# A change to a kernel

A Trainium2 kernel in raw Bass. Each change is traced through the code before it is run; then its result is given, and at the end why.

## The inputs

The reference program's inputs, by name, type and shape:

~~~text
x: float32 [4, 512, 256]
ctx_1024: float32 [4, 1601, 256]
mask_SxS2_ik0: int32 [512, 1601]
g_xattn: float32 [1]
g_ffn: float32 [1]
L0_xattn_Wq: float32 [256, 256]
L0_xattn_bq: float32 [256]
L0_xattn_Wk: float32 [256, 256]
L0_xattn_bk: float32 [256]
L0_xattn_Wv: float32 [256, 256]
L0_xattn_bv: float32 [256]
L0_xattn_Wo: float32 [256, 256]
L0_xattn_bo: float32 [256]
L0_ffn_W1: float32 [1024, 256]
L0_ffn_b1: float32 [1024]
L0_ffn_W2: float32 [256, 1024]
L0_ffn_b2: float32 [256]
~~~

## The kernel

This version passes the check below. Parts that the changes do not touch are left out, as marked.

~~~python
from contextlib import ExitStack
import concourse.bass as bass
from concourse import mybir
F32 = mybir.dt.float32
F32R = mybir.dt.float32r
BF16 = mybir.dt.bfloat16
I32 = mybir.dt.int32
ALU = mybir.AluOpType
ACT = mybir.ActivationFunctionType
AX = mybir.AxisListType
P = 128
BATCH, TOK, D = 4, 512, 256
KEYS = 1601
FF = 1024
TT = TOK // P
DC = D // P
# ... lines 17 to 19 left out
FT = FF // P
NCH = 4
CW = -(-KEYS2 // NCH)
CW += CW % 2
CSTART = [0] + [KEYS2 - (NCH - 1 - c) * (CW - 2) - (CW - 2) for c in range(1, NCH)]
CEND = CSTART[1:] + [KEYS2]
NS = TT * NCH
AHEAD = 6
HALF = 2 * 4 * P
EPS = 1e-5
SCALE = 0.25
MASKED = -float(2.0 ** 127)
# ... lines 32 to 40 stand in the diff
        u = [f"T{n - AHEAD}"]
        if first:
            u += EXTRA_S.get(n, [])
        if n == NS - 2 and not last:
            u.append("X0")
        if n == NS - 1 and not last:
            u.append("X1")
        plan["score"][n] = u
    plan["drain"] = (["T10", "T11", "T12", "T13"] if last
                     else ["T10", "Q0", "T11", "Q1", "T12", "T13"])
    for k in range(KT):
# ... lines 52 to 56 left out
        if 4 <= k < 12 and not last:
            u.append(f"C{k - 4}")
        if first:
            u += EXTRA_K.get(k, [])
        plan["key"][k] = u
    order = sum((plan["score"][n] for n in range(AHEAD, NS)), []) + plan["drain"]
# ... lines 63 to 69 left out
def by_act(name):
    return name == "Wvo" or name[0] not in NO_ACT
class Batch:
    def __init__(self, b):
        self.b = b
        self.first = isinstance(b, int) and b == 0
        self.last = isinstance(b, int) and b == BATCH - 1
        self.plan, self.order = ((FIRST_PLAN, FIRST) if self.first else
                                 (LAST_PLAN, LAST) if self.last else (MID_PLAN, MID))
    def base(self, order_len, first_len, pro_len):
        if self.first:
            return pro_len
        return (self.b - 1) * order_len + (pro_len + first_len)
    def use(self, name):
        return self.base(len(MID), len(FIRST), len(PRO)) + self.order.index(name)
    def bank(self, name):
        at = 0 if self.first else len(FIRST)
        return (len(PRO) + at + self.order.index(name)) % EB
    def hi(self, name):
        n = [sum(map(by_act, o)) for o in (MID, FIRST, PRO)]
        return self.base(*n) + sum(map(by_act, self.order[:self.order.index(name)]))
assert len(MID) % EB == 0 and NS % SB == 0
def pro_hi(name):
    return sum(map(by_act, PRO[:PRO.index(name)]))
# ... lines 94 to 97 left out
def build(nc, x, ctx_in, mask, g_x, g_f, Wq, bq, Wk, bk, Wv, bv, Wo, bo, W1, b1, W2, b2, out):
    with ExitStack() as stack:
        def sb(name, shape, dt):
            return stack.enter_context(nc.sbuf_tensor(name, shape, dt))
        def sem(name):
            return stack.enter_context(nc.semaphore(name))
# ... lines 104 to 113 left out
        pt_hi, _ = region("pt_hi", [P, KT, TOK], F32R)
        pt_lo, _ = region("pt_lo", [P, KT, TOK], F32R)
        c_hi, c_at = region("c_hi", [P, KT, D], F32R)
        c_lo, _ = region("c_lo", [P, KT, D], F32R)
        cT_hi, _ = region("cT_hi", [P, DC, KEYS2], F32R)
        cT_lo, _ = region("cT_lo", [P, DC, KEYS2], F32R)
        raw, _ = region("raw", [P, KT, D], F32)
        probs, _ = region("probs", [P, 2, KEYS], F32)
        mbias, _ = region("mbias", [P, TT, KEYS], BF16)
        qT_hi, _ = region("qT_hi", [P, DC, TOK], F32R)
        qT_lo, _ = region("qT_lo", [P, DC, TOK], F32R)
        xT_hi, _ = region("xT_hi", [P, DC, TOK], F32R)
        xT_lo, _ = region("xT_lo", [P, DC, TOK], F32R)
        xl, _ = region("xl", [P, TT, D], F32)
        xr, _ = region("xr", [P, TT, D], F32)
        hid, hid_at = region("hid", [P, 2, TOK], F32)
        xn2, _ = region("xn2", [P, TT, D], F32)
        w1T, w1T_at = region("w1T", [P, DC, FF], F32R)
        w2T, w2T_at = region("w2T", [P, FT, D], F32R)
        m_hi, _ = region("m_hi", [P, DC, D], F32R)
        m_lo, _ = region("m_lo", [P, DC, D], F32R)
        vo_hi, _ = region("vo_hi", [P, DC, D], F32R)
        vo_lo, _ = region("vo_lo", [P, DC, D], F32R)
        junk, _ = region("junk", [P, 2, D], BF16)
        U, _ = region("U", [P, D], F32)
        tb1, _ = region("tb1", [P, D], F32)
        tb2, _ = region("tb2", [P, D], F32)
        ident, _ = region("ident", [P, P], F32)
        tmp, _ = region("tmp", [P, 2 * TOK], F32)
        bqc, _ = region("bqc", [P, DC], F32)
        bkc, _ = region("bkc", [P, DC], F32)
        bvc, _ = region("bvc", [P, DC], F32)
        b1c, _ = region("b1c", [P, FT], F32)
        uc, _ = region("uc", [P, 3], F32)
        tg, _ = region("tg", [P, 2], F32)
        graw, _ = region("graw", [P, 2], F32)
        cmax, _ = region("cmax", [P, NCH], F32)
        nmax, _ = region("nmax", [P, TT], F32)
        sums, _ = region("sums", [P, TT, 2], F32)
        tot, _ = region("tot", [P, TT], F32)
        rec, _ = region("rec", [P, TT], F32)
        gain, _ = region("gain", [P, TT], F32)
        r_next, _ = region("r_next", [P, TT], F32)
        r_now, _ = region("r_now", [P, TT], F32)
        stats, _ = region("stats", [P, TT, 6], F32)
        mv, _ = region("mv", [P, TT, 2], F32)
        var, _ = region("var", [P, TT], F32)
        nhalf, _ = region("nhalf", [P, TT], F32)
        rs, _ = region("rs", [P, TT], F32)
        rt, _ = region("rt", [P, TT], F32)
        wsum, _ = region("wsum", [P, 1], F32)
        thr, _ = region("thr", [P, 2], F32)
        gate, _ = region("gate", [P, NS + 5], F32)
        pgate, _ = region("pgate", [P, 2], F32)
        ones, ones_at = region("ones", [P, P], F32)
        assert place[0] <= nc.sbuf_usable_end, place[0]
        mask_i = alias("mask_i", [P, TT, KEYS], I32, c_at)
        wraw = alias("wraw", [P, 4, DC, D], F32, w2T_at)
        wT = alias("wT", [P, 3, DC, D], F32, w1T_at)
        rep = alias("rep", [P, 2, DC, P], F32, w1T_at + 3 * DC * D * 4)
        w1raw = alias("w1raw", [P, FT, D], F32, hid_at)
        w2raw = alias("w2raw", [P, DC, FF], F32, hid_at)
        s_ps = [stack.enter_context(nc.psum_tensor(f"s_ps{i}", [P, 512], F32)) for i in range(SB)]
        e_ps = [stack.enter_context(nc.psum_tensor(f"e_ps{i}", [P, 512], F32)) for i in range(EB)]
        acc = [stack.enter_context(nc.psum_tensor(f"acc{i}", [P, 512], F32)) for i in range(2)]
        e_full, e_hi, e_free = sem("e_full"), sem("e_hi"), sem("e_free")
        s_full, s_biased, s_masked = sem("s_full"), sem("s_biased"), sem("s_masked")
        max_ready, exp_done = sem("max_ready"), sem("exp_done")
        pv_full, attn_hi, attn_split = sem("pv_full"), sem("attn_hi"), sem("attn_split")
        y_full, y_taken = sem("y_full"), sem("y_taken")
        xn_ready, xn2_ready, r_ready = sem("xn_ready"), sem("xn2_ready"), sem("r_ready")
        xl_loaded, xr_loaded, raw_loaded = sem("xl_loaded"), sem("xr_loaded"), sem("raw_loaded")
# ... lines 186 to 191 stand in the diff
        const_ready, ident_zero = sem("const_ready"), sem("ident_zero")
        tern_minus, tern_sum, tern = sem("tern_minus"), sem("tern_sum"), sem("tern")
        h_hi = sem("h_hi")
        wsum_ready, rep_ready = sem("wsum_ready"), sem("rep_ready")
        out_stored = sem("out_stored")
        xv = x.rearrange("b (t p) d -> b p t d", p=P)
        ov = out.rearrange("b (t p) d -> b p t d", p=P)
# ... lines 199 to 204 left out
        def weight_half(h):
            if h < 2:
                return w1raw[:, 4 * h:4 * h + 4, :], tmp[:].rearrange("p (f d) -> p f d", d=D)
            return (w2raw[:, :, (h - 2) * 512:(h - 1) * 512],
                    tmp[:].rearrange("p (c f) -> p c f", c=DC))
        block = stack.enter_context(nc.Block())
        @block.sync
        def _(sp):
            def load_x(dst, b, done):
                sp.dma_start(dst[:], of(xv, b, "b p t d -> (b p) t d")).then_inc(done, 16)
            def load_context(b):
                sp.dma_start(raw[:, 0:KT - 1, :],
# ... lines 217 to 234 stand in the diff
                at = Batch(b)
# ... lines 236 to 242 stand in the diff
                if not at.first:
# ... lines 244 to 250 stand in the diff
                    sp.wait_ge(c_split, b + 1)
                    if at.first:
                        sp.wait_ge(e_full, len(PRO))
                    load_context(b + 1)
                for h in range(2):
                    sp.wait_ge(y_taken, b * TT + 2 * h + 2)
                    sp.dma_start(of(ov, b, "b p t d -> (b p) t d")[:, 2 * h:2 * h + 2, :],
                                 xr[:, 2 * h:2 * h + 2, :]).then_inc(out_stored, 16)
            batch(0)
            with sp.Fori(1, BATCH - 1) as b:
                batch(b)
            batch(BATCH - 1)
# ... lines 263 to 275 stand in the diff
            nc.gpsimd.memset(f32(cT_hi[:, :, KEYS:KEYS2]), 0.0).then_inc(const_ready, 1)
            nc.gpsimd.memset(f32(cT_lo[:, :, KEYS:KEYS2]), 0.0).then_inc(const_ready, 1)
            pool.wait_ge(ident_zero, 1)
            nc.gpsimd.affine_select(out=ident[:], in_=ident[:], compare_op=ALU.not_equal, fill=1.0,
                                    base=0, pattern=[[-1, P]],
                                    channel_multiplier=1).then_inc(const_ready, 1)
            pool.wait_ge(const_ready, 5)
# ... lines 283 to 289 stand in the diff
                for dst, a, z in ((P, 0, KT - 1), (KREM, KT - 1, KT)):
                    ins = nc.gpsimd.tensor_copy(c_hi[0:dst, a:z, :], raw[0:dst, a:z, :])
                ins.then_inc(pool_step, 1)
                pool.wait_ge(pool_step, b + 1)
                for dst, a, z in ((P, 0, KT - 1), (KREM, KT - 1, KT)):
                    ins = nc.gpsimd.tensor_tensor(c_lo[0:dst, a:z, :], raw[0:dst, a:z, :],
                                                  f32(c_hi[0:dst, a:z, :]), ALU.subtract)
                ins.then_inc(c_split, 1)
            def ternarise(half):
                w, t = weight_half(half)
# ... lines 300 to 306 stand in the diff
                    split_context(b)
                pool.wait_ge(e_free, Batch(0).use("bvo") + 1)
                pool.wait_ge(xr_loaded, 16 * b + 16)
                for t in range(TT):
                    ins = nc.gpsimd.tensor_tensor(xr[:, t, :], xr[:, t, :], tb1[:], ALU.add)
                ins.then_inc(xb_ready, 1)
                if at.first:
                    for half in range(4):
                        ternarise(half)
                pool.wait_ge(xn2_ready, b + 1)
# ... lines 317 to 322 stand in the diff
                batch(b)
            batch(BATCH - 1)
        @block.tensor
        def _(pe):
            def begin(count, name, bank):
                if isinstance(count, int) and count < EB:
                    return e_ps[bank]
                pe.wait_ge(e_free, count + (1 - EB))
# ... lines 331 to 333 left out
            def split_product(ps, parts, start, stop):
                for i, (l, r) in enumerate(parts):
                    ins = nc.tensor.matmul(ps, l, r, start=start and i == 0,
                                           stop=stop and i == len(parts) - 1)
                return ins
            def scores(b, n):
                t, c = divmod(n, NCH)
                if not (isinstance(b, int) and b == 0 and n < SB):
                    pe.wait_ge(s_masked, b * NS + (n - SB + 1))
                if t == 0:
                    g = min((CEND[c] - 1) // 512, 3)
                    if isinstance(b, int) and b == 0:
                        pe.wait_ge(e_free, PRO.index(f"C{2 * g + 1}") + 1)
                        pe.wait_ge(const_ready, 5)
                    else:
                        pe.wait_ge(e_free, Batch(b - 1).use(f"C{2 * g + 1}") + 1)
                parts = []
                for d in range(DC):
                    q = slice(t * P, (t + 1) * P)
                    k = slice(CSTART[c], CEND[c])
                    parts += [(qT_hi[:, d, q], cT_hi[:, d, k]), (qT_lo[:, d, q], cT_hi[:, d, k]),
                              (qT_hi[:, d, q], cT_lo[:, d, k])]
                split_product(s_ps[c % SB][:, 0:CEND[c] - CSTART[c]], parts, True, True
                              ).then_inc(s_full, 1)
            def exchange(count, name, bank, b):
                kind, i = name[0], int(name[1:]) if name[1:].isdigit() else 0
                ps = begin(count, name, bank)
                if kind == "T":
                    t, c = divmod(i, 4)
                    pe.wait_ge(exp_done, 2 * TT * b + (2 * t + c // 2 + 1))
                    for j, k in enumerate(range(4 * c, min(4 * c + 4, KT))):
# ... lines 365 to 367 left out
                elif kind in "XY":
                    if kind == "X":
                        pe.wait_ge(xn_ready, b + 1)
                        src = xl
                    else:
                        pe.wait_ge(xn2_ready, b + 1)
                        src = xn2
                    for t in range(TT):
                        ins = turn(ps[:, t * P:(t + 1) * P], src[:, t, i * P:(i + 1) * P], P)
                elif kind == "C":
                    g, d = divmod(i, DC)
                    pe.wait_ge(raw_loaded, 32 * b + 32)
                    for j, k in enumerate(range(4 * g, min(4 * g + 4, KT))):
                        n = min(P, KEYS - k * P)
# ... lines 382 to 388 stand in the diff
                    for d in range(DC):
                        m = slice(i * P, (i + 1) * P)
                        parts += [(m_hi[:, d, m], xT_hi[:, d, :]), (m_hi[:, d, m], xT_lo[:, d, :]),
                                  (m_lo[:, d, m], xT_hi[:, d, :])]
                    ins = split_product(ps[:], parts, True, True)
                elif kind == "O":
                    pe.wait_ge(attn_split, b + 1)
# ... lines 396 to 409 left out
                elif name in ("WqT", "WkT", "WvT"):
                    w = ("WqT", "WkT", "WvT").index(name)
                    pe.wait_ge(vo_loaded if w == 2 else qk_loaded, 32)
                    for e in range(DC):
                        for r in range(DC):
                            ins = turn(ps[:, e * D + r * P:e * D + (r + 1) * P],
                                       wraw[:, w, r, e * P:(e + 1) * P], P)
                elif name in ("M", "Wvo"):
                    pe.wait_ge(e_free, count)
                    w = 0 if name == "M" else 2
                    for r in range(DC):
                        for e in range(DC):
                            right = wT[:, 1, e, :] if name == "M" else wraw[:, 3, e, :]
# ... lines 423 to 425 left out
                elif name == "UC":
                    pe.wait_ge(rep_ready, 1)
                    for col, w, left, right in (
                            (0, D, lambda e: rep[:, 0, e, :], lambda e: wT[:, 0, e, :]),
                            (D, 1, lambda e: rep[:, 0, e, :], lambda e: bqc[:, e:e + 1]),
                            (D + 1, 1, lambda e: wT[:, 1, e, 0:P], lambda e: bqc[:, e:e + 1]),
                            (D + 2, 1, lambda e: wT[:, 1, e, P:D], lambda e: bqc[:, e:e + 1])):
# ... lines 433 to 435 left out
                elif name == "bvo":
                    pe.wait_ge(rep_ready, 2)
                    for e in range(DC):
                        ins = nc.tensor.matmul(ps[:, 0:D], rep[:, 1, e, :], wraw[:, 3, e, :],
                                               start=e == 0, stop=e == DC - 1)
                elif kind == "S":
                    pe.wait_ge(wsum_ready, i)
                    ins = nc.tensor.matmul(ps[:, 0:1], ones[:], wsum[:], start=True, stop=True)
                elif kind == "A":
# ... lines 445 to 465 stand in the diff
            def batch(b):
                at = Batch(b)
                for n in range(AHEAD, NS):
                    scores(b, n)
                    for name in at.plan["score"][n]:
                        one(at, name)
# ... lines 472 to 474 left out
                if not at.first:
                    pe.wait_ge(y_taken, b * TT)
                for k in range(KT):
                    if k % 4 == 0:
                        pe.wait_ge(e_free, at.use(f"T{12 + k // 4}") + 1)
# ... lines 480 to 490 left out
                if not at.last:
                    scores(b + 1, 0)
                    scores(b + 1, 1)
                one(at, "O0")
                one(at, "O1")
                if not at.last:
                    for n in range(2, AHEAD):
                        scores(b + 1, n)
                one(at, "Y0")
                one(at, "Y1")
                pe.wait_ge(e_free, at.use("Y1") + 1)
                one(at, "H0")
                one(at, "H1")
                for f in range(FT):
                    pe.wait_ge(e_free, at.use(f"H{f}") + 1)
                    for t in range(TT):
                        q = slice(t * P, (t + 1) * P)
                        ps = acc[t // 2][:, (t % 2) * D:(t % 2 + 1) * D]
                        for i, h in enumerate((pt_hi, pt_lo)):
# ... lines 510 to 522 left out
        def shape_of(name):
# ... lines 524 to 534 left out
            if kind == "C":
# ... lines 536 to 538 left out
            if name == "M":
                return (m_hi, m_lo), P, lambda a: a[:], DC * D, DC
            if name == "Wvo":
# ... lines 542 to 546 left out
        def _(act):
            def high(count, name, bank, b):
                (dst, _), rows, pick, width, parts = shape_of(name)
                act.wait_ge(e_full, count + 1)
                bias, scale = 0.0, 1.0
                if name[0] == "Q":
                    i = int(name[1])
                    bias = uc[:, 1 + i:2 + i]
                if name == "M":
                    scale = SCALE
                nc.scalar.activation(pick(dst), psum_view(bank, rows, width, parts),
                                     ACT.Identity, bias=bias, scale=scale).then_inc(e_hi, 1)
            def one(at, name):
                if not by_act(name):
                    return
                b = at.b + 1 if name[0] in "XQC" else at.b
                high(at.use(name), name, at.bank(name), b)
            def add_r(b, n):
                t, c = divmod(n, NCH)
                if n == 0:
                    act.wait_ge(r_ready, b + 1)
                act.wait_ge(s_full, b * NS + (n + 1))
                w = CEND[c] - CSTART[c]
                nc.scalar.activation(s_ps[c % SB][:, 0:w], s_ps[c % SB][:, 0:w], ACT.Identity,
                                     bias=r_now[:, t:t + 1]).then_inc(s_biased, 1)
            def exps(b, t, h):
                if h == 0:
                    act.wait_ge(max_ready, b * TT + (t + 1))
# ... lines 575 to 596 stand in the diff
                    add_r(b, n)
                    t, c = divmod(n, NCH)
                    if c == 0:
                        exps(b, t - 1, 1) if t > 1 else None
                    for name in at.plan["score"][n]:
                        one(at, name)
                    if c == NCH - 1 and t < TT - 1:
                        exps(b, t, 0)
                for i, name in enumerate(at.plan["drain"]):
                    one(at, name)
                    if i < 2:
                        exps(b, TT - 1, i)
                for k in range(KT):
                    for name in at.plan["key"][k]:
                        one(at, name)
                act.wait_ge(pv_full, b + 1)
                for d in range(DC):
# ... lines 614 to 620 stand in the diff
                    name = f"H{f}"
                    act.wait_ge(e_full, at.use(name) + 1)
                    if f > 1:
# ... lines 624 to 630 stand in the diff
            batch(BATCH - 1)
        @block.vector
        def _(dve):
            step = {"base": 0, "n": 0}
            def link(ins):
                step["n"] += 1
                ins.then_inc(dve_step, 1)
# ... lines 638 to 640 left out
            def low(count, hi_count, name, bank, b):
# ... lines 642 to 644 left out
                if name[0] == "Q" or name == "M":
                    i = int(name[1]) if name[0] == "Q" else 0
                    ins = nc.vector.scalar_tensor_tensor(
                        out=pick(dlo), in0=ps, in1=hi, op1=ALU.subtract,
                        scalar=uc[:, 1 + i:2 + i] if name[0] == "Q" else SCALE,
                        op0=ALU.add if name[0] == "Q" else ALU.mult)
                else:
                    ins = nc.vector.tensor_tensor(pick(dlo), ps, hi, ALU.subtract)
                ins.then_inc(e_free, 1)
            def take(count, name, bank):
                kind, i = name[0], int(name[1:]) if name[1:].isdigit() else 0
                dve.wait_ge(e_full, count + 1)
                ps = e_ps[bank]
                if name in ("WqT", "WkT", "WvT"):
                    w = ("WqT", "WkT", "WvT").index(name)
                    ins = nc.vector.tensor_copy(
                        wT[:, w, :, :], ps[:].rearrange("p (e r) -> p e r", e=DC))
                elif name == "UC":
                    nc.vector.tensor_copy(U[:], ps[:, 0:D])
                    ins = nc.vector.tensor_scalar(uc[:], ps[:, D:D + 3], SCALE, None, ALU.mult)
                elif name == "bvo":
                    link(nc.vector.tensor_tensor(tb1[:], ps[:, 0:D], tb1[:], ALU.add))
                    nc.vector.tensor_scalar(tb1[:], tb1[:], tg[:, 0:1], None, ALU.mult)
                    ins = nc.vector.tensor_scalar(tb2[:], tb2[:], tg[:, 1:2], None, ALU.mult)
                elif kind == "S":
                    link(nc.vector.tensor_scalar(wsum[:], ps[:, 0:1], 1.0 / (FF * D), 1e-8,
                                                 ALU.mult, ALU.max))
                    nc.vector.tensor_scalar(thr[:, 0:1], wsum[:], 0.5, None, ALU.mult)
                    ins = nc.vector.tensor_scalar(thr[:, 1:2], wsum[:], -0.5, None, ALU.mult)
# ... lines 674 to 679 left out
                ins.then_inc(e_free, 1)
            def one(at, name):
                if by_act(name):
                    b = at.b + 1 if name[0] in "XQC" else at.b
                    low(at.use(name), at.hi(name), name, at.bank(name), b)
                else:
                    take(at.use(name), name, at.bank(name))
            def mask_scores(b, n):
                t, c = divmod(n, NCH)
                dve.wait_ge(s_biased, b * NS + (n + 1))
                pin(n)
                w = min(CEND[c], KEYS) - CSTART[c]
                k = slice(CSTART[c], CSTART[c] + w)
                nc.vector.tensor_tensor_reduce(probs[:, t % 2, k], s_ps[c % SB][:, 0:w], mbias[:, t, k],
                                               1.0, MASKED, ALU.add, ALU.max,
                                               cmax[:, c:c + 1]).then_inc(s_masked, 1)
                if c == NCH - 1:
                    dve.wait_ge(s_masked, b * NS + (n + 1))
                    nc.vector.tensor_reduce(nmax[:, t:t + 1], cmax[:], AX.X, ALU.max,
                                            negate=True).then_inc(max_ready, 1)
            def ln_stats(src):
                for t in range(TT):
                    ins = nc.vector.bn_stats(stats[:, t, :], src[:, t, :])
                link(ins)
                pin(NS if src is xl else NS + 1)
                for t in range(TT):
                    ins = nc.vector.bn_aggr(mv[:, t, :], stats[:, t, :])
                link(ins)
            def ln_seed():
                link(nc.vector.tensor_scalar(var[:], mv[:, :, 1], EPS, None, ALU.add))
                nc.vector.tensor_scalar(nhalf[:], var[:], -0.5, None, ALU.mult)
                link(nc.vector.tensor_scalar(rt[:].bitcast(I32), var[:].bitcast(I32), 1, None,
                                             ALU.logical_shift_right))
                link(nc.vector.tensor_scalar(rs[:].bitcast(I32), rt[:].bitcast(I32), -1.0,
                                             float(RSQRT_SEED), ALU.mult, ALU.add))
            def ln_newton():
                link(nc.vector.tensor_tensor(rt[:], rs[:], rs[:], ALU.mult))
                link(nc.vector.tensor_tensor(rt[:], rt[:], nhalf[:], ALU.mult))
                link(nc.vector.scalar_tensor_tensor(out=rs[:], in0=rt[:], scalar=1.5, in1=rs[:],
                                                    op0=ALU.add, op1=ALU.mult))
            def ln_apply(src, dst, done):
                for t in range(TT):
                    ins = nc.vector.tensor_scalar(dst[:, t, :], src[:, t, :], mv[:, t, 0:1],
                                                  rs[:, t:t + 1], ALU.subtract, ALU.mult)
                ins.then_inc(done, 1)
            def row_terms(b):
                dve.wait_ge(xn_ready, b + 1)
                pin(NS + 4)
                for t in range(TT):
                    ins = nc.vector.tensor_tensor_reduce(junk[:, t % 2, :], xl[:, t, :], U[:],
                                                         SCALE, uc[:, 0:1], ALU.mult, ALU.add,
                                                         r_next[:, t:t + 1])
                    if t % 2:
                        link(ins)
                        pin(NS + 2 + t // 2)
            def publish_r():
                nc.vector.tensor_copy(r_now[:], r_next[:]).then_inc(r_ready, 1)
            def rows_gain(b):
                dve.wait_ge(exp_done, 2 * TT * b + 2 * TT)
                link(nc.vector.tensor_tensor(tot[:], sums[:, :, 0], sums[:, :, 1], ALU.add))
                link(nc.vector.reciprocal(rec[:], tot[:]))
                link(nc.vector.tensor_scalar(gain[:], rec[:], tg[:, 0:1], None, ALU.mult))
            def attended(at, i):
# ... lines 743 to 745 left out
                dve.wait_ge(e_full, at.use(name) + 1)
                for j in range(2):
                    t = 2 * i + j
                    ins = nc.vector.scalar_tensor_tensor(
                        out=xr[:, t, :], in0=e_ps[at.bank(name)][:, j * D:(j + 1) * D],
                        scalar=gain[:, t:t + 1], in1=xr[:, t, :], op0=ALU.mult, op1=ALU.add)
                ins.then_inc(e_free, 1)
            def mask_to_bias(t):
# ... lines 754 to 815 stand in the diff
                            ln_stats(xl)
                        elif n == AHEAD + 4:
                            ln_seed()
                        elif n == AHEAD + 5:
                            ln_newton()
                        elif n == AHEAD + 6:
                            ln_newton()
                            ln_newton()
                        elif n == AHEAD + 7:
                            ln_apply(xl, xl, xn_ready)
                        elif n == AHEAD + 8:
                            row_terms(b + 1)
                for name in at.plan["drain"]:
                    if name == "Q1":
                        publish_r()
                    one(at, name)
                for k in range(KT):
                    for name in at.plan["key"][k]:
# ... lines 834 to 841 stand in the diff
                        sum_of_weights(2)
                for d in range(DC):
                    dve.wait_ge(attn_hi, b * DC + (d + 1))
                    ins = nc.vector.tensor_tensor(pt_lo[:, FT + d, :], acc[d][:],
# ... lines 846 to 852 stand in the diff
                ln_stats(xr)
                if not at.last:
                    mask_scores(b + 1, 2)
                ln_seed()
                if not at.last:
                    mask_scores(b + 1, 3)
                ln_newton()
                ln_newton()
                if not at.last:
                    mask_scores(b + 1, 4)
                ln_newton()
                ln_apply(xr, xn2, xn2_ready)
                if not at.last:
                    mask_scores(b + 1, 5)
                one(at, "Y0")
                one(at, "Y1")
                for f in range(FT):
# ... lines 870 to 872 left out
                    nc.vector.tensor_tensor(pt_lo[:, f, :], hid[:, f % 2, :],
                                            f32(pt_hi[:, f, :]), ALU.subtract).then_inc(e_free, 1)
                for t in range(TT):
# ... lines 876 to 879 left out
                    nc.vector.scalar_tensor_tensor(
                        out=xr[:, t, :], in0=acc[t // 2][:, (t % 2) * D:(t % 2 + 1) * D],
                        scalar=tg[:, 1:2], in1=xr[:, t, :], op0=ALU.mult,
                        op1=ALU.add).then_inc(y_taken, 1)
                return step["n"]
            def sum_of_weights(i):
                src = w1raw if i == 1 else w2raw
                dve.wait_ge(w1_loaded if i == 1 else w2_loaded, 16)
                nc.vector.tensor_reduce(wsum[:], src[:], AX.XY, ALU.add,
# ... lines 889 to 895 stand in the diff
                                               ).then_inc(tern_minus, 1)
            n0 = batch(0, pro_steps)
            with dve.Fori(1, BATCH - 1) as b:
                n1 = batch(b, (b - 1) * BODY_STEPS + (pro_steps + n0))
            assert n1 == BODY_STEPS, n1
            batch(BATCH - 1, (BATCH - 2) * BODY_STEPS + pro_steps + n0)
_INS = ['x', 'ctx_1024', 'mask_SxS2_ik0', 'g_xattn', 'g_ffn', 'L0_xattn_Wq', 'L0_xattn_bq',
# ... lines 903 to 921 left out
~~~

## The check

Each version is built for the chip and then run in the instruction-level simulator with its race detector on. The run must end, and the outputs must be finite and agree with the reference within bounds. A version can fail by a data race, a semaphore race, a deadlock, NaN or inf, wrong values, a read of memory that it has not written, or a refusal by the build. The simulator fills memory that was never written with NaN and refuses most reads of bytes that still belong to an earlier tile.

## Change 1, to the kernel above

~~~diff
--- before.py
+++ after.py
@@ -32,9 +32,10 @@
 RSQRT_SEED = 0x5F3759DF
 EB = 4
 SB = 2
-PRO = (["X0", "X1", "WqT", "WkT", "M", "UC", "Q0", "Q1"] + [f"C{i}" for i in range(8)])
-EXTRA_S = {6: ["WvT"], 7: ["Wvo"], 8: ["bvo"], 9: ["S1"], 13: ["A0", "A1"]}
-EXTRA_K = {3: ["A2", "A3"], 6: ["S2"], 9: ["B0", "B1"], 12: ["B2", "B3"]}
+PRO = ["WqT", "WkT", "M", "UC", "X0", "X1", "C0", "C1", "Q0", "Q1"] + [f"C{i}" for i in range(2, 8)]
+PRO_SCORES = {"C3": [0], "C5": [1], "C7": [2, 3, 4, 5]}
+EXTRA_S = {6: ["WvT"], 7: ["Wvo"], 8: ["bvo"], 9: ["S1"]}
+EXTRA_K = {0: ["A0", "A1"], 3: ["A2", "A3"], 6: ["S2"], 9: ["B0", "B1"], 12: ["B2", "B3"]}
 def uses(first, last):
     plan = {"score": {}, "key": {}}
     for n in range(AHEAD, NS):
@@ -186,6 +187,7 @@
         xb_ready, x1b_ready = sem("xb_ready"), sem("x1b_ready")
         c_split, pool_step, dve_step = sem("c_split"), sem("pool_step"), sem("dve_step")
         qk_loaded, vo_loaded, bias_loaded = sem("qk_loaded"), sem("vo_loaded"), sem("bias_loaded")
+        qk_bias_loaded, pool_mask_ready = sem("qk_bias_loaded"), sem("pool_mask_ready")
         mask_loaded = [sem(f"mask_loaded{t}") for t in range(TT)]
         mask_ready = sem("mask_ready")
         w1_loaded, w2_loaded, gate_ready = sem("w1_loaded"), sem("w2_loaded"), sem("gate_ready")
@@ -217,18 +219,32 @@
                              of(cfull, b, "b p t d -> (b p) t d")).then_inc(raw_loaded, 16)
                 sp.dma_start(raw[0:KREM, KT - 1, :],
                              of(crem, b, "b p d -> (b p) d")).then_inc(raw_loaded, 16)
+            def load_weight(i, w, done):
+                sp.dma_start(wraw[:, i, :, :], w.rearrange("(c p) n -> p c n", p=P)
+                             ).then_inc(done, 16)
+            def load_column(dst, src, done):
+                sp.dma_start(dst[:], src.rearrange("(c p) -> p c", p=P),
+                             allow_slow_non_contiguous=True).then_inc(done, 16)
+            load_weight(0, Wq, qk_loaded)
+            load_weight(1, Wk, qk_loaded)
             load_x(xl, 0, xl_loaded)
-            for i, w in enumerate((Wq, Wk)):
-                sp.dma_start(wraw[:, i, :, :], w.rearrange("(c p) n -> p c n", p=P)
-                             ).then_inc(qk_loaded, 16)
+            load_column(bkc, bk, qk_bias_loaded)
+            load_column(bqc, bq, qk_bias_loaded)
             load_context(0)
             for t in range(TT):
                 sp.dma_start(mask_i[:, t, :], mask[t * P:(t + 1) * P, :]
                              ).then_inc(mask_loaded[t], 16)
                 if t == 1:
-                    for i, w in ((2, Wv), (3, Wo)):
-                        sp.dma_start(wraw[:, i, :, :], w.rearrange("(c p) n -> p c n", p=P)
-                                     ).then_inc(vo_loaded, 16)
+                    for i, g in enumerate((g_x, g_f)):
+                        sp.dma_start(graw[:, i:i + 1], g.partition_broadcast(P)
+                                     ).then_inc(bias_loaded, 16)
+                    load_column(bvc, bv, bias_loaded)
+                    load_weight(2, Wv, vo_loaded)
+                    load_weight(3, Wo, vo_loaded)
+                    for dst, src in ((tb1, bo), (tb2, b2)):
+                        sp.dma_start(dst[:], src.partition_broadcast(P)).then_inc(bias_loaded, 16)
+                    load_column(b1c, b1, bias_loaded)
+                if t == 2:
                     sp.dma_start(w1raw[:], W1.rearrange("(t p) d -> p t d", p=P)
                                  ).then_inc(w1_loaded, 16)
             def batch(b):
@@ -236,7 +252,6 @@
                 if not at.last:
                     if at.first:
                         sp.wait_ge(r_ready, 1)
-                        sp.wait_ge(e_full, PRO.index("X1") + 1)
                     else:
                         sp.wait_ge(e_full, at.base(len(MID), len(FIRST), len(PRO)))
                     load_x(xl, b + 1, xl_loaded)
@@ -244,7 +259,7 @@
                     sp.wait_ge(out_stored, b * (16 * 2))
                 load_x(xr, b, xr_loaded)
                 if at.first:
-                    sp.wait_ge(tern, 2)
+                    sp.wait_ge(e_full, at.use("A3") + 1)
                     sp.dma_start(w2raw[:], W2.rearrange("(c p) f -> p c f", p=P)
                                  ).then_inc(w2_loaded, 16)
                 if not at.last:
@@ -263,13 +278,6 @@
             sp.wait_ge(out_stored, BATCH * 2 * 16)
         @block.gpsimd
         def _(pool):
-            for dst, src in ((bqc, bq), (bkc, bk), (bvc, bv), (b1c, b1)):
-                pool.dma_start(dst[:], src.rearrange("(c p) -> p c", p=P),
-                               allow_slow_non_contiguous=True).then_inc(bias_loaded, 16)
-            for i, g in enumerate((g_x, g_f)):
-                pool.dma_start(graw[:, i:i + 1], g.partition_broadcast(P)).then_inc(bias_loaded, 16)
-            for dst, src in ((tb1, bo), (tb2, b2)):
-                pool.dma_start(dst[:], src.partition_broadcast(P)).then_inc(bias_loaded, 16)
             nc.gpsimd.memset(ident[:], 0.0).then_inc(ident_zero, 1)
             nc.gpsimd.memset(ones[:], 1.0).then_inc(const_ready, 1)
             nc.gpsimd.memset(pgate[:], 0.0).then_inc(const_ready, 1)
@@ -283,7 +291,8 @@
             def split_context(b):
                 pool.wait_ge(raw_loaded, 32 * b + 32)
                 if isinstance(b, int) and b == 0:
-                    pool.wait_ge(mask_ready, TT)
+                    pool.wait_ge(mask_ready, 1)
+                    pool.wait_ge(pool_mask_ready, TT - 1)
                 else:
                     pool.wait_ge(pv_full, b)
                 nc.gpsimd.tensor_tensor(pgate[:, 0:1], pgate[:, 1:2], pgate[:, 1:2], ALU.add)
@@ -300,7 +309,7 @@
                 pool.wait_ge(tern_minus, half + 1)
                 nc.gpsimd.tensor_tensor(t, t, w, ALU.add).then_inc(tern_sum, 1)
                 pool.wait_ge(tern_sum, half + 1)
-                nc.gpsimd.tensor_tensor(t, w, t, ALU.subtract).then_inc(tern, 1)
+                nc.gpsimd.tensor_tensor(w, w, t, ALU.subtract).then_inc(tern, 1)
             def batch(b):
                 at = Batch(b)
                 if not at.first:
@@ -317,6 +326,10 @@
                 for t in range(TT):
                     ins = nc.gpsimd.tensor_tensor(xr[:, t, :], xr[:, t, :], tb2[:], ALU.add)
                 ins.then_inc(x1b_ready, 1)
+            for t in range(1, TT):
+                pool.wait_ge(mask_loaded[t], 16)
+                nc.gpsimd.tensor_scalar(mbias[:, t, :], mask_i[:, t, :], 0, MASKED, ALU.is_equal,
+                                        ALU.mult).then_inc(pool_mask_ready, 1)
             split_context(0)
             batch(0)
             with pool.Fori(1, BATCH - 1) as b:
@@ -382,7 +395,7 @@
                         ins = turn(ps[:, j * P:j * P + n], raw[0:n, k, d * P:(d + 1) * P], n)
                 elif kind == "Q":
                     if isinstance(b, int) and b == 0:
-                        pe.wait_ge(e_free, PRO.index("M") + 1)
+                        pe.wait_ge(e_free, PRO.index("X1") + 1)
                     else:
                         pe.wait_ge(e_free, Batch(b - 1).use("X1") + 1)
                     parts = []
@@ -445,21 +458,21 @@
                     pe.wait_ge(tern, i // 2 + 1)
                     for f in range(4):
                         ins = turn(ps[:, f * P:(f + 1) * P],
-                                   tmp[:, f * D + (i % 2) * P:f * D + (i % 2 + 1) * P], P)
+                                   w1raw[:, 4 * (i // 2) + f, (i % 2) * P:(i % 2 + 1) * P], P)
                 elif kind == "B":
                     pe.wait_ge(tern, 2 + i // 2 + 1)
                     for f in range(2):
                         for d in range(DC):
-                            at = d * 512 + (2 * (i % 2) + f) * P
+                            at = (2 * i + f) * P
                             ins = turn(ps[:, f * D + d * P:f * D + (d + 1) * P],
-                                       tmp[:, at:at + P], P)
+                                       w2raw[:, d, at:at + P], P)
                 ins.then_inc(e_full, 1)
             def prologue():
                 pe.wait_ge(const_ready, 5)
                 for i, name in enumerate(PRO):
                     exchange(i, name, i % EB, 0)
-                for n in range(AHEAD):
-                    scores(0, n)
+                    for n in PRO_SCORES.get(name, []):
+                        scores(0, n)
             def one(at, name):
                 b = at.b + 1 if name[0] in "XQC" else at.b
                 exchange(at.use(name), name, at.bank(name), b)
@@ -575,22 +588,11 @@
                 v = probs[:, t % 2, 0:HALF] if h == 0 else probs[:, t % 2, HALF:KEYS]
                 nc.scalar.activation(v, v, ACT.Exp, bias=nmax[:, t:t + 1],
                                      accum_out=sums[:, t, h:h + 1]).then_inc(exp_done, 1)
-            act.wait_ge(bias_loaded, 8 * 16)
-            nc.scalar.activation(tg[:], graw[:], ACT.Tanh).then_inc(gate_ready, 1)
-            for i, name in enumerate(PRO):
-                if name == "Q0":
-                    act.wait_ge(e_free, PRO.index("UC") + 1)
-                if by_act(name):
-                    high(i, name, i % EB, 0)
-            def head(b):
-                add_r(b, 0)
-                add_r(b, 1)
-                add_r(b, 2)
-                add_r(b, 3)
-                exps(b, 0, 0)
-                exps(b, 0, 1)
-                add_r(b, 4)
-                add_r(b, 5)
+            def head(b, n):
+                add_r(b, n)
+                if n == NCH - 1:
+                    exps(b, 0, 0)
+                    exps(b, 0, 1)
             def batch(b):
                 at = Batch(b)
                 for n in range(AHEAD, NS):
@@ -614,7 +616,8 @@
                     nc.scalar.activation(pt_hi[:, FT + d, :], acc[d][:],
                                          ACT.Identity).then_inc(attn_hi, 1)
                 if not at.last:
-                    head(b + 1)
+                    for n in range(AHEAD):
+                        head(b + 1, n)
                 one(at, "Y0")
                 one(at, "Y1")
                 for f in range(FT):
@@ -624,7 +627,16 @@
                         act.wait_ge(e_free, at.use(f"H{f - 2}") + 1)
                     nc.scalar.activation(hid[:, f % 2, :], e_ps[at.bank(name)][:], ACT.Gelu,
                                          bias=b1c[:, f:f + 1]).then_inc(e_hi, 1)
-            head(0)
+            for i, name in enumerate(PRO):
+                if name == "Q0":
+                    act.wait_ge(e_free, PRO.index("UC") + 1)
+                if by_act(name):
+                    high(i, name, i % EB, 0)
+                if name == "C7":
+                    act.wait_ge(bias_loaded, 6 * 16)
+                    nc.scalar.activation(tg[:], graw[:], ACT.Tanh).then_inc(gate_ready, 1)
+                for n in PRO_SCORES.get(name, []):
+                    head(0, n)
             batch(0)
             with act.Fori(1, BATCH - 1) as b:
                 batch(b)
@@ -754,62 +766,57 @@
                 dve.wait_ge(mask_loaded[t], 16)
                 nc.vector.tensor_scalar(mbias[:, t, :], mask_i[:, t, :], 0, MASKED, ALU.is_equal,
                                         ALU.mult).then_inc(mask_ready, 1)
-            dve.wait_ge(xl_loaded, 16)
-            ln_stats(xl)
-            ln_seed()
-            for _ in range(3):
-                ln_newton()
-            ln_apply(xl, xl, xn_ready)
-            dve.wait_ge(bias_loaded, 8 * 16)
-            dve.wait_ge(const_ready, 5)
-            dve.wait_ge(gate_ready, 1)
-            for e in range(DC):
-                ins = nc.vector.tensor_scalar(rep[:, 0, e, :], ones[:], bkc[:, e:e + 1], None,
-                                              ALU.mult)
-            ins.then_inc(rep_ready, 1)
-            for e in range(DC):
-                ins = nc.vector.tensor_scalar(rep[:, 1, e, :], ones[:], bvc[:, e:e + 1], None,
-                                              ALU.mult)
-            ins.then_inc(rep_ready, 1)
+            def replicate(i, column):
+                for e in range(DC):
+                    ins = nc.vector.tensor_scalar(rep[:, i, e, :], ones[:], column[:, e:e + 1],
+                                                  None, ALU.mult)
+                ins.then_inc(rep_ready, 1)
+            def head(b, n):
+                mask_scores(b, n)
             for i, name in enumerate(PRO):
                 if by_act(name):
                     low(i, pro_hi(name), name, i % EB, 0)
                 else:
                     take(i, name, i % EB)
-                if name == "UC":
-                    dve.wait_ge(e_free, i + 1)
+                if name == "WkT":
+                    dve.wait_ge(xl_loaded, 16)
+                    ln_stats(xl)
+                    dve.wait_ge(qk_bias_loaded, 32)
+                    dve.wait_ge(const_ready, 5)
+                    replicate(0, bkc)
+                    ln_seed()
+                    for _ in range(3):
+                        ln_newton()
+                    ln_apply(xl, xl, xn_ready)
+                if name == "X1":
+                    dve.wait_ge(e_free, PRO.index("UC") + 1)
                     row_terms(0)
                     publish_r()
-            mask_to_bias(0)
-            def head_a(b):
-                mask_scores(b, 0)
-                mask_scores(b, 1)
-            mask_to_bias_at = {AHEAD: 2, AHEAD + 2: 3}
-            dve.wait_ge(mask_ready, 1)
-            head_a(0)
-            mask_scores(0, 2)
-            mask_scores(0, 3)
-            mask_to_bias(1)
-            dve.wait_ge(mask_ready, 2)
-            mask_scores(0, 4)
-            mask_scores(0, 5)
+                if name == "C1":
+                    mask_to_bias(0)
+                    dve.wait_ge(mask_ready, 1)
+                for n in PRO_SCORES.get(name, []):
+                    if n == NCH:
+                        dve.wait_ge(pool_mask_ready, 1)
+                    head(0, n)
+            dve.wait_ge(bias_loaded, 6 * 16)
+            replicate(1, bvc)
             pro_steps = step["n"]
             def batch(b, base):
                 at = Batch(b)
                 step["base"], step["n"] = base, 0
                 for n in range(AHEAD, NS):
-                    if at.first and n in mask_to_bias_at:
-                        mask_to_bias(mask_to_bias_at[n])
-                        dve.wait_ge(mask_ready, mask_to_bias_at[n] + 1)
+                    if at.first and n % NCH == 0:
+                        dve.wait_ge(pool_mask_ready, n // NCH)
                     mask_scores(b, n)
                     for name in at.plan["score"][n]:
                         one(at, name)
                         if at.first and name == "S1":
                             half_ternary(0)
-                        if at.first and name == "A1":
-                            half_ternary(1)
                     if at.first and n == AHEAD + 1:
                         sum_of_weights(1)
+                    if at.first and n == NS - 1:
+                        half_ternary(1)
                     if not at.last:
                         if n == AHEAD + 3:
                             dve.wait_ge(xl_loaded, 16 * b + 32)
@@ -834,8 +841,8 @@
                         one(at, name)
                         if at.first and name == "S2":
                             half_ternary(2)
-                        if at.first and name == "B1":
-                            half_ternary(3)
+                    if at.first and k == 8:
+                        half_ternary(3)
                     if k == 1:
                         rows_gain(b)
                     if at.first and k == 5:
@@ -846,7 +853,8 @@
                                                   f32(pt_hi[:, FT + d, :]), ALU.subtract)
                 ins.then_inc(attn_split, 1)
                 if not at.last:
-                    head_a(b + 1)
+                    mask_scores(b + 1, 0)
+                    mask_scores(b + 1, 1)
                 attended(at, 0)
                 attended(at, 1)
                 dve.wait_ge(e_free, at.use("O1") + 1)
@@ -889,7 +897,10 @@
                                         apply_absolute_value=True).then_inc(wsum_ready, 1)
             def half_ternary(h):
                 w, t = weight_half(h)
-                dve.wait_ge(e_free, Batch(0).use(("S1", "A1", "S2", "B1")[h]) + 1)
+                if h % 2 == 0:
+                    dve.wait_ge(e_free, Batch(0).use(("S1", "S2")[h // 2]) + 1)
+                if h > 0:
+                    dve.wait_ge(tern, h)
                 link(nc.vector.tensor_scalar(t, w, thr[:, 0:1], None, ALU.is_gt))
                 nc.vector.scalar_tensor_tensor(out=t, in0=w, scalar=thr[:, 1:2], in1=t,
                                                op0=ALU.is_lt, op1=ALU.subtract
~~~

### Trace

1. Hunks in order.
 - `PRO` is reordered and `PRO_SCORES` added; `A0`, `A1` move from score 13 to key 0.
 - Semaphores `qk_bias_loaded` and `pool_mask_ready` are added.
 - SP loads are reordered, and the bias and gate loads move from Pool to SP.
 - SP drops its `X1` wait; the `w2raw` load waits on `A3` instead of `tern` 2.
 - Pool builds `mbias` tiles 1..3 and `split_context(0)` waits for that; `ternarise` writes in place into `w`.
 - PE: `Q` waits on `X1`; `A` and `B` read `w1raw`/`w2raw`; prologue scores are interleaved.
 - ACT: the prologue loop moves after `batch`, with the tanh at `C7`.
 - DVE: the prologue is interleaved; the `gate_ready` wait goes; the `half_ternary` sites and waits change.

2. New `PRO` indices: WqT 0, WkT 1, M 2, UC 3, X0 4, X1 5, C0 6, C1 7, Q0 8, Q1 9, C2 10, C3 11, C4 12, C5 13, C6 14, C7 15. The length is still 16, so `bank` and `base` stay aligned with `EB = 4`.

3. Bias counts. On `bias_loaded`: two gate columns, `bvc`, `tb1`, `tb2`, `b1c`, so 6 × 16, equal to both waits `6 * 16`. On `qk_bias_loaded`: `bkc` and `bqc`, 32, equal to the DVE wait. PE reads `bqc` in `UC` behind `rep_ready` 1, which DVE raises only after that wait. Every moved column has a covering wait.

4. Removed `dve.wait_ge(gate_ready, 1)`: is `tg` safe at `bvo`? ACT issues the tanh at `C7`, before `add_r(0, 2)`; DVE waits for that chunk's `s_biased` in `mask_scores(0, 2)`, long before `bvo` at score 8. The Trainium skill's PSUM page gives ScalarE a strict FIFO queue, and the increment is on a later engine instruction there. The order reaches DVE through `s_biased`.

5. Removed `sp.wait_ge(e_full, PRO.index("X1") + 1)`: can the next `xl` load overwrite `xl` while PE transposes it? `r_ready` comes from `publish_r`, which DVE issues after `low` for X1. That `low` needs ACT's `high`, which waits `act.wait_ge(e_full, count + 1)`. PE's read is therefore finished, and `row_terms` links its reads ahead of `publish_r`.

6. M and UC: `pe.wait_ge(e_free, count)` with count 2 covers both weight takes. `Q` waits `PRO.index("X1") + 1` = 6, covering M, UC, X0 and X1. ACT's Q bias column waits on `UC`, and DVE's own wait on `UC` sits at X1. The inputs of `Q` are ordered.

7. Next, the interleaved scores. Assuming `KEYS2` is 1602 (its line is left out), `CW` is 402, `CSTART` is [0, 402, 802, 1202] and `CEND` is [402, 802, 1202, 1602]. Groups g are 0, 1, 2, 3, so the `cT` waits name C1, C3, C5, C7. `PRO_SCORES` issues score 0 after C3, score 1 after C5, and 2..5 after C7: no PE deadlock from the `cT` side.

8. Scores also read `qT_hi` and `qT_lo`. Which wait orders that with Q0 and Q1? In the old list Q0 and Q1 were 6 and 7 and C1 was 9, so `e_free >= 10` for C1 implied both Q splits. In the new list C1 is 7, so `pe.wait_ge(e_free, PRO.index(f"C{2 * g + 1}") + 1)` for score 0 waits only `e_free >= 8`. Q0's `low` gives increment 9 and Q1's gives 10.

9. Does an earlier PE wait close this? PE has just run C3, index 11, whose `begin` waits `e_free >= 11 + (1 - 4) = 8`. C2's wait was 7, Q1's `begin` 6, Q0's 5. `raw_loaded` and `const_ready` say nothing about Q. `s_masked` is skipped for batch 0 with `n < SB`. The largest `e_free` value PE knows at score 0 is therefore 8: C1 is split, while Q0 and Q1 need not be.

10. On the machine: DVE finishes `low` for C1, raising `e_free` to 8, then runs the block `if name == "C1": mask_to_bias(0); dve.wait_ge(mask_ready, 1)`. That waits for the first mask DMA and passes over 1601 int32 columns. Only afterwards does it reach `low` for Q0, which writes `qT_lo`. PE at value 8 goes through C3 and straight to score 0, whose parts include `(qT_lo[:, d, q], cT_hi[:, d, k])`. ACT's Q writes to `qT_hi` are not waited for by PE either. The read of `qT_lo` probably comes before its write, and nothing orders them.

11. Score 1: issued after C5 with `begin` at 10, and its own wait is C3 + 1 = 12, so Q is covered. Scores 2..5 wait 14 or more where `t == 0`, and PE stays in order after that. Middle batches use `Batch(b - 1).use("C1")`, with Q in the drain ahead of the key-loop C items, so Q precedes C1 there. Only batch 0's score 0 is exposed.

12. Pool mask: `mask_i` aliases `c_hi` and `c_lo` (25616 of 26624 bytes). `split_context(0)` waits `mask_ready` 1 and follows Pool's own three tiles with `pool_mask_ready` 3. DVE waits 1 at n = 4, 2 at n = 8, 3 at n = 12. The counts match tiles 1, 2 and 3.

13. Ternary in place: `half_ternary(1)` waits `tern` 1 before reusing `tmp`; halves 2 and 3 wait `tern` 2 and 3. `A` waits `i // 2 + 1` and `B` waits `3 + i // 2`; the column start for `B` peaks at (6 + 1) × 128 = 896, inside 1024. `w2raw` overlays `w1raw`, and its load waits for `A3` on `e_full`, after PE's last `w1raw` read. `xn2` and `hid` are written only after B3 in key 12. This part holds.

14. Weighing: the unordered pair is PE's score 0 reading `qT_hi`/`qT_lo` against the ACT and DVE writes of Q0 and Q1. The missing order holds on every schedule, since no semaphore connects them. The likely stale read could also appear as NaN or as an unwritten read, but the race detector should name the unordered access first. The forecast is a data race in the prologue.

Verdict before the run: it fails with a data race (chance of passing: 5 in 100).

### Result

The version failed with a data race.

~~~text
RaceCondition: Single-core race (core 0)
READ(qT_hi_58) without proper synchronization with prior op WRITE(qT_hi_58) which is Activation instruction #6, but this READ is only synchronized with Activation instructions through #5.
Prior Instruction I-2110 : ACT Activation wait:S[e_full]>=9 out=[dt.float32r@qT_hi_58_set:[[1024, 128], [1, 512]]] in=[dt.float32@e_ps0_set:[[512, 128], [1, 512]], dt.float32@uc_82_set+1:[[3, 128], [1, 1]], 1, 0] func=ActivationFunctionType.Identity  update:S[e_hi]++1
Current Instruction I-397 :  PE Matmult wait:S[const_ready]>=5 out=[dt.float32@s_ps0_set:[[512, 128], [1, 402]]] in=[dt.float32r@cT_hi_53_set:[[3204, 128], [1, 402]], dt.float32r@qT_hi_58_set:[[1024, 128], [1, 128]]] start_tensor_calc=True stop_tensor_calc=False tile_size=(128, 128) tile_position=(0, 0) 
~~~

## Why change 1 failed

Another version passed the same check. Against the failing version:

~~~diff
--- before.py
+++ after.py
@@ -356,7 +356,7 @@
                 if t == 0:
                     g = min((CEND[c] - 1) // 512, 3)
                     if isinstance(b, int) and b == 0:
-                        pe.wait_ge(e_free, PRO.index(f"C{2 * g + 1}") + 1)
+                        pe.wait_ge(e_free, max(PRO.index(f"C{2 * g + 1}"), PRO.index("Q1")) + 1)
                         pe.wait_ge(const_ready, 5)
                     else:
                         pe.wait_ge(e_free, Batch(b - 1).use(f"C{2 * g + 1}") + 1)
~~~

The printed lines decide the rule: an `e_free` wait covers only work up to the `PRO` entry it names.

Change 1 puts C1 at index 7 and Q0, Q1 at 8 and 9. Score 0 (g = 0) waits `PRO.index(f"C{2 * g + 1}") + 1` = 8. PE's largest earlier wait, `begin` for C3, is also 11 - 3 = 8. That count proves C1's `low`, which follows ACT's C1 write. ACT's prologue writes run M, X0, X1, C0, C1, Q0, so Q0 is #6, as in the message: `wait:S[e_full]>=9`, bank `e_ps0`, PE covered through #5. The matmul's `qT_hi` read is thus unordered with Q0's write.

In the passing kernel Q0 and Q1 stood at 6 and 7 and C1 at 9, so the same expression gave 10 and covered both.

The repair's `max(PRO.index(f"C{2 * g + 1}"), PRO.index("Q1")) + 1` gives max(7, 9) + 1 = 10, Q1's `low`, after both `high` writes. That cures it; the waits of 12, 14 and 16 for chunks 1 to 3 are unchanged.

A chip is exposed too: the Trainium skill's architecture page says engines run in parallel and synchronise only through semaphores. DVE writes `qT_lo` only after `mask_to_bias(0)`, so score 0 would likely read it too early (not run).

The trace in hindsight. The forecast was right, by the right cause. Steps 8 and 9 decided it: score 0 waits for 8 while Q0 and Q1 need 9 and 10, and C3's `begin` adds only 8. The reported pair is the `qT_hi` half of step 14's pair.

Step 7 assumed `KEYS2` 1602 from a left-out line; the message's 402 columns and pitch 3204 = 2 × 1602 confirm it. Step 12's byte fit rests on `KT` and a placement not printed. Step 4 leans on ScalarE queue order for `tg`.

The repaired version leaves steps 4, 5, 12 and 13's places unaltered and passed, so the checker found no fault there; a chip was not run.

To carry over. When a list whose indices serve as semaphore counts is reordered, recompute each such wait and list every operand of the consumer, checking that the new count still covers those ordered only by their old place in the list.
